# A change to a kernel

A Trainium2 kernel in raw Bass. Each change is traced through the code before it is run; then its result is given, and at the end why.

## The inputs

From the reference program:

~~~python
kernel_name = 'mk_gnn_preln_d2_gnn_r8_310ea3'
~~~

The reference program's inputs, by name, type and shape:

~~~text
x: float32 [6250, 64]
src: int32 [206250]
dst: int32 [206250]
L0_gnn_W1: float32 [64, 128]
L0_gnn_b1: float32 [128]
L0_gnn_W2: float32 [128, 128]
L0_gnn_b2: float32 [128]
L0_gnn_W3: float32 [128, 128]
L0_gnn_b3: float32 [128]
L0_gnn_W4: float32 [128, 64]
L0_gnn_b4: float32 [64]
L1_gnn_WM1: float32 [64, 128]
L1_gnn_bM1: float32 [128]
L1_gnn_WM2: float32 [128, 128]
L1_gnn_bM2: float32 [128]
L1_gnn_WM3: float32 [128, 64]
L1_gnn_bM3: float32 [64]
L1_gnn_WU1: float32 [128, 128]
L1_gnn_bU1: float32 [128]
L1_gnn_WU2: float32 [128, 128]
L1_gnn_bU2: float32 [128]
L1_gnn_WU3: float32 [128, 64]
L1_gnn_bU3: float32 [64]
~~~

## The kernel

This version passes the check below. Parts that the changes do not touch are left out, as marked.

~~~python
import numpy as np
import concourse.bass as bass
from concourse import mybir
from contextlib import ExitStack
FP32 = mybir.dt.float32
BF16 = mybir.dt.bfloat16
I32 = mybir.dt.int32
I16 = mybir.dt.int16
FP32R = mybir.dt.float32r
FP16 = mybir.dt.float16
U16 = mybir.dt.uint16
U8 = mybir.dt.uint8
# ... lines 13 to 16 left out
P = 128
N = 6250
E = 206250
F = 64
H = 128
NW = -(-N // P)
NCH = -(-E // P)
EP = (NCH + 1) * P
NPIV = -(-NCH // P)
FAR = 64 * P
RUN = 64
# ... lines 28 to 34 stand in the diff
GROUP = 32
GROUPS = P // GROUP
HOT_RING = 5
CNT_RING = 3
# ... lines 39 to 43 left out
STEP = 4
SPANS = [(0, 2), (2, 6)] + [(w, min(w + 2 * STEP, NW)) for w in range(6, NW, 2 * STEP)]
PIECE = 7
# ... lines 47 to 53 stand in the diff
    def sb(self, name, shape, dt=FP32):
        return self.ctx.enter_context(self.nc.sbuf_tensor(f"{self.tag}_{name}", shape, dt))
    def ps(self, name, shape, dt=FP32):
        return self.ctx.enter_context(self.nc.psum_tensor(f"{self.tag}_{name}", shape, dt))
    def sem(self, name):
        return self.sems.enter_context(self.nc.semaphore(f"{self.tag}_{name}"))
# ... lines 60 to 64 left out
    return max(g for g, first in enumerate(FIRST_PAIR) if first <= u)
# ... lines 66 to 80 left out
def build(nc, sems, dram, a, xres, sums, keys, seen_sums, ident, load_rest):
    with Phase(nc, "build", sems) as ph:
        sb = ph.sb
# ... lines 84 to 90 stand in the diff
        node = sb("node", [P, NW])
        node_half = sb("node_half", [P, NW])
        grid_lo = sb("grid_lo", [P, P], BF16)
        grid_a = sb("grid_a", [P, NA], BF16)
        ones = sb("ones", [P, P])
# ... lines 96 to 98 left out
        small_b = sb("small_b", [P, P], BF16)
# ... lines 100 to 110 left out
        rows = sb("rows", [P, NW, P], I16)
# ... lines 112 to 127 left out
        ps_out = [ph.ps(f"ps_out{i}", [P, 2, 256]) for i in range(2)]
# ... lines 129 to 167 left out
        with nc.Block() as block:
            @block.sync
            def _(sp):
# ... lines 171 to 179 left out
                for i in range(A_RING):
                    sp.wait_ge(stored[i], 16 * PIECES * len(range(i, NU, A_RING)))
            @block.gpsimd
            def _(pool):
# ... lines 184 to 186 left out
                nc.gpsimd.memset(ones[:, :], 1.0).then_inc(consts, 1)
# ... lines 188 to 190 left out
                nc.gpsimd.iota(grid_lo[:, :], [[1, P]], 0, 0, **kw).then_inc(consts, 1)
                nc.gpsimd.iota(grid_a[:, :], [[1, NA]], 0, 0, **kw).then_inc(consts, 1)
# ... lines 193 to 199 stand in the diff
                                                     bass.IndirectOffsetOnAxis(ap=row_i[:, w:w + 1], axis=0)
                                                     ).then_inc(rows_early if early else rows_in[g], 16)
                def gather_edges(g, lo, hi):
                    pool.wait_ge(starts_known, g + 1)
                    for w in range(lo, hi):
                        nc.gpsimd.indirect_dma_start(edges[:, w, :, :].rearrange("p e k -> p (e k)"), None, a["edges"],
                                                     bass.IndirectOffsetOnAxis(ap=start_i[:, w:w + 1], axis=0)
                                                     ).then_inc(edges_in[g], 16)
# ... lines 208 to 217 stand in the diff
                gather_rows(2, half, SPANS[2][1])
                gather_edges(2, *SPANS[2])
                for t in range(base(NU)):
                    for g in range(2, len(SPANS)):
                        lo, hi = SPANS[g]
# ... lines 223 to 232 left out
            def _(dve):
                v = nc.vector
                done = [0]
                def link(ins):
                    done[0] += 1
                    ins.then_inc(links, 1)
                    dve.wait_ge(links, done[0])
# ... lines 240 to 279 left out
                def match(hot, grid, k, width, u, c, n):
                    shape = [P, n, width // 2, 2]
# ... lines 282 to 350 left out
                for u in range(1, NU):
                    if u > 1:
                        chunk_hots(u, 0, P)
                    for q in range(GROUPS):
# ... lines 355 to 359 left out
                        for g in range(2, len(SPANS)):
                            if (u, q) == (FIRST_PAIR[g] - 1, 0):
                                find_keys(g)
                            if g >= 3 and (u, q) == (FIRST_PAIR[g] - 3, 0):
                                find_starts(g)
# ... lines 365 to 371 stand in the diff
                    act.wait_ge(counted, b + 1)
                    if u >= KEY_RING:
                        act.wait_ge(hot_ready, GROUPS * (u - KEY_RING + 1))
                    nc.scalar.activation(keys_t[:, u % KEY_RING, :, :, :], ps_key[b % CNT_RING][:, :, :, None].broadcast_to([P, 2, P, 2]),
                                         ACT.Identity).then_inc(keys_copied, 1)
                def copy_counts(u, k):
                    b = base(u) + k
                    if k == 0 and u >= A_RING:
                        act.wait_ge(stored[u % A_RING], 16 * PIECES * (u // A_RING))
# ... lines 381 to 442 left out
            def _(pe):
                def turn_keys(u, bank):
                    pe.wait_ge(keyed, group_of(u) + 1)
                    for k in range(2):
                        last = nc.tensor.transpose(ps_key[bank][:, k, :], keys[:, k, 2 * u:2 * u + 2, :].rearrange("p w e -> p (w e)"),
                                                   ident_b[:, :])
                    return last
                def count(u, k):
# ... lines 451 to 458 left out
                    for odd in range(2):
                        kind = (BF16, FP16)[odd]
                        for j, c in enumerate(d[odd::2]):
# ... lines 462 to 464 left out
                            for t in range(both(u)):
                                e = slice(t * RUN, (t + 1) * RUN)
                                last = nc.tensor.matmul(ps_cnt[b % CNT_RING][:, t, j * NW:(j + 1) * NW],
                                                        hot_lo[s % HOT_RING][e, c % GROUP, :].bitcast(kind),
                                                        hot_a[u % 2][e, c, 0:NW].bitcast(kind),
                                                        start=(c == d[0]), stop=(c == d[-1]))
                    last.then_inc(counted, 1)
# ... lines 472 to 478 stand in the diff
                                pe.wait_ge(part2, PIECES)
                                pe.wait_ge(tags, 5)
                            if u >= 2:
# ... lines 482 to 490 stand in the diff
                pe.wait_ge(piv_hot, 1)
                for j in range(NPIV):
                    last = nc.tensor.matmul(ps_hist, piv_lo[:, j, :], piv_hi[:, j, :], start=(j == 0), stop=(j == NPIV - 1))
                last.then_inc(hist_out, 1)
                pe.wait_ge(hist_ready, 1)
                nc.tensor.matmul(ps_row, tri[:, :], hist[:, :], start=True, stop=False)
                nc.tensor.matmul(ps_row, ones[:, :], hist_sum[:, :], start=False, stop=True).then_inc(ranked, 1)
                pe.wait_ge(consts, 9)
                turn_keys(0, 2).then_inc(first_turned, 1)
                def take_off(q, w, parts, last):
# ... lines 501 to 503 left out
                    ins.then_inc(last, 1)
# ... lines 505 to 514 left out
                for q, w in enumerate(sevenths):
# ... lines 516 to 518 left out
                    pe.wait_ge(part1, min(PIECES, q + PIECES - 1))
# ... lines 520 to 529 left out
                use(NU - 1, 0, both(NU - 1) * (NW + 1))
def counts_of(pattern):
    table, seen = [], {}
    for engine in pattern:
        seen[engine] = seen.get(engine, 0) + 1
        table.append((engine, seen[engine]))
    return table
RAW_RING = 4
WIDE_RING = 3
AHEAD = 2
EXPAND = counts_of([("dve", "act")[(e % PIECES) % 2] if e else "pool" for e in range(2 * BLOCKS * PIECES)])
def windows(b):
    return slice(4 * b, min(4 * b + 4, NW))
def columns(b):
    return slice(4 * b * P, min(4 * b + 4, NW) * P)
def net(nc, sems, dram, xres, sums, hT, keys, seen_sums, ident, W, Bc, left, out):
# ... lines 546 to 552 stand in the diff
        xT = sb("xT", [P, 512])
        h1_parts = sb("h1_parts", [P, 512], FP32R)
        wm_high = sb("wm_high", [P, H], I32)
        wm = [sb(f"wm{i}", [P, H], FP32R) for i in range(2)]
        hid = [sb(f"hid{i}", [P, 512]) for i in range(3)]
        high = sb("high", [P, 4, H], I32)
        mid = sb("mid", [P, 4, F])
        h1 = sb("h1", [P, 4, F])
        squares = sb("squares", [P, 4, F])
# ... lines 562 to 567 stand in the diff
        tally = sb("tally", [P, 4, NW])
        totals = sb("totals", [P, 2])
# ... lines 570 to 586 stand in the diff
            ph.sem("norm_" + n) for n in ("sum", "mean", "centre", "square", "sqsum", "root", "inverse", "done"))
        h1_high, h1_split, wm_ready = (ph.sem("p1_" + n) for n in ("h1_high", "h1_split", "wm_ready"))
        turned1, h1_copied, product_m1, relu_m1, product_m2, relu_m2, out_m3, y_ready, y_high, y_split = (
            ph.sem("p1_" + n) for n in ("turned", "h1_copied", "product_m1", "relu_m1", "product_m2", "relu_m2", "out_m3",
                                        "y_ready", "y_high", "y_split"))
# ... lines 592 to 598 stand in the diff
        checks = ph.sem("check_steps")
# ... lines 600 to 602 left out
        check_out = ph.sem("check_out")
        def pieces(number):
            return range(number * BLOCKS * PIECES, (number + 1) * BLOCKS * PIECES)
        chain = pieces(1)[1:PIECES]
# ... lines 607 to 612 stand in the diff
                eng.wait_ge(used, e - WIDE_RING + 1)
            n = nb(e)
            return issue(expanded[e % WIDE_RING][:, 0:n, :, :].rearrange("p w a d -> p (w a d)"),
                         raw[e % RAW_RING][:, 0:n, :, :].rearrange("p w a d -> p (w a d)"))
        def store(sp, b):
            w = windows(b)
            sp.wait_ge(r_ready, b + 1)
            sp.dma_start(out[:, w.start * F:w.stop * F].rearrange("p (w f) -> p w f", f=F), xres[:, w, :]).then_inc(stored, 16)
        with nc.Block() as block:
            @block.sync
            def _(sp):
                for e in range(2 * BLOCKS * PIECES):
                    if e >= RAW_RING:
                        engine, n = EXPAND[e - RAW_RING]
                        sp.wait_ge(grown[engine], n)
# ... lines 628 to 636 left out
                sp.wait_ge(stored, 16 * BLOCKS)
            @block.gpsimd
            def _(pool):
                nc.gpsimd.memset(ones[:, :], 1.0).then_inc(check_consts, 1)
                nc.gpsimd.iota(node[:, :], [[P, NW]], TAG, 1, allow_small_or_imprecise_dtypes=True).then_inc(check_consts, 1)
                done = [0]
                def link(ins):
# ... lines 644 to 651 stand in the diff
                    link(nc.gpsimd.tensor_scalar(source, keys[:, 1, w, :], 0.0, None, ALU.is_ge))
                    link(nc.gpsimd.tensor_tensor(inside, source, inside, ALU.mult))
                    link(nc.gpsimd.tensor_scalar(source, keys[:, 1, w, :], float(P), None, ALU.mult))
                    link(nc.gpsimd.tensor_tensor(source, source, keys[:, 0, w, :], ALU.add))
                    link(nc.gpsimd.tensor_tensor(source, source, inside, ALU.mult))
                    for half in (32, 16, 8, 4, 2):
                        link(nc.gpsimd.tensor_tensor(tagged[:, :, :, 0:half], tagged[:, :, :, 0:half], tagged[:, :, :, half:2 * half],
# ... lines 659 to 664 stand in the diff
                def grow(e):
                    expand(dve, v.tensor_copy, e).then_inc(grown["dve"], 1)
                v.memset(eps[:, :], 1e-5).then_inc(eps_set, 1)
                def split_weights():
                    twice = W["L1_gnn_WM1_twice"]
                    v.tensor_scalar(wm_high[:, :], twice[:, :].bitcast(I32), -4096, None, ALU.bitwise_and).then_inc(wm_ready, 1)
# ... lines 671 to 698 stand in the diff
                        n = w.stop - w.start
                        wide = [P, n, F]
                        def st(k):
                            return stats[:, k, 0:n, None].broadcast_to(wide)
                        if i == 0:
                            dve.wait_ge(used, PIECES * (b + 1))
                            if b:
# ... lines 706 to 714 stand in the diff
                                dve.wait_ge(y_split, b)
                            v.tensor_tensor(mid[:, 0:n, :], ps_f[:, 0:n, :], Bc["L0_gnn_b4"][:, None, :].broadcast_to(wide),
                                            ALU.add).then_inc(x1_half, 1)
                            dve.wait_ge(x1_half, b + 1)
                            v.tensor_tensor(xres[:, w, :], xres[:, w, :], mid[:, 0:n, :], ALU.add).then_inc(x1_ready, 1)
                            dve.wait_ge(x1_ready, b + 1)
                            v.tensor_reduce(stats[:, 0, 0:n], xres[:, w, :], AX.X, ALU.add).then_inc(n_sum, 1)
                            dve.wait_ge(n_sum, b + 1)
                            v.tensor_scalar(stats[:, 1, 0:n], stats[:, 0, 0:n], 1.0 / F, None, ALU.mult).then_inc(n_mean, 1)
# ... lines 724 to 726 left out
                            v.tensor_tensor(h1[:, 0:n, :], xres[:, w, :], st(1), ALU.subtract).then_inc(n_centre, 1)
                        if i == 2:
                            dve.wait_ge(n_square, b + 1)
                            v.tensor_reduce(stats[:, 2, 0:n], squares[:, 0:n, :], AX.X, ALU.add).then_inc(n_sqsum, 1)
# ... lines 731 to 783 left out
                def compare():
                    dve.wait_ge(tallied, PIECES)
                    dve.wait_ge(check_consts, 2)
                    v.scalar_tensor_tensor(tally[:, 2, :], tally[:, 0, :], float(TAG), tally[:, 1, :], ALU.mult, ALU.add).then_inc(checks, 1)
                    dve.wait_ge(checks, 1)
                    v.tensor_tensor(tally[:, 3, :], tally[:, 2, :], node[:, :], ALU.add).then_inc(checks, 1)
                    v.tensor_reduce(totals[:, 0:1], tally[:, 0, :], AX.X, ALU.add).then_inc(checks, 1)
                    dve.wait_ge(checks, 3)
                    v.tensor_tensor(tally[:, 2, :], tally[:, 3, :], seen_sums[:, :, 0], ALU.not_equal).then_inc(checks, 1)
                    dve.wait_ge(checks, 4)
                    v.tensor_reduce(totals[:, 1:2], tally[:, 2, :], AX.X, ALU.add).then_inc(checked, 1)
                def flag_rest():
                    dve.wait_ge(check_out, 1)
                    v.tensor_scalar(wrong[:, :], ps_check[0:1, 0:1], float(E), None, ALU.not_equal).then_inc(checks, 1)
                    dve.wait_ge(checks, 5)
                    v.scalar_tensor_tensor(left[:, :], ps_check[0:1, 1:2], 0.0, wrong[:, :], ALU.is_gt, ALU.max).then_inc(checks, 1)
                    dve.wait_ge(checks, 6)
                for e in [*pieces(0), *pieces(1)]:
                    if e + AHEAD < pieces(1).stop and EXPAND[e + AHEAD][0] == "dve" and e not in chain:
                        grow(e + AHEAD)
                    if e == 3:
                        split_weights()
                    if e == 2 * PIECES + 6:
                        compare()
                    if e == 4 * PIECES:
                        flag_rest()
                    b, i = e // PIECES - 1, e % PIECES
                    if b < BLOCKS:
                        stage1(b, i)
                    else:
                        stage2(b - BLOCKS, i)
                    if e == pieces(1)[PIECES - 1]:
# ... lines 816 to 821 left out
            def _(act):
                def grow(e):
                    expand(act, lambda to, x: nc.scalar.activation(to, x, ACT.Identity), e).then_inc(grown["act"], 1)
# ... lines 825 to 846 stand in the diff
                    w = windows(b)
                    n = w.stop - w.start
                    if i == 0:
                        act.wait_ge(product3, b + 1)
                        relu(hid[0][:, 0:n * P], ps_m[:, 0:n * P], "L0_gnn_b3", relu3)
# ... lines 852 to 874 left out
                for e in [*pieces(0), *pieces(1)]:
# ... lines 876 to 882 left out
                    if e in chain and EXPAND[e + AHEAD][0] == "act":
                        grow(e + AHEAD)
                for i in range(PIECES):
                    stage2(BLOCKS - 1, i)
            @block.tensor
# ... lines 888 to 931 stand in the diff
                    for k in range(PIECE):
                        c = i * PIECE + k
                        for ps, lo in ((ps_hi, 0), (ps_lo, H)):
                            last = nc.tensor.matmul(ps[(b + 1) % 2][:, 0:n * P], first[:, c, lo:lo + H],
                                                    expanded[e % WIDE_RING][:, 0:n, k, :], start=(c == 0), stop=(c == NW - 1))
                    last.then_inc(used, 1)
                def use2(e):
                    b, i = (e // PIECES) % BLOCKS, e % PIECES
                    engine, count = EXPAND[e]
                    pe.wait_ge(grown[engine], count)
                    if i == 0 and b < 2:
                        pe.wait_ge(x_ready, BLOCKS - 1 + b)
# ... lines 944 to 948 left out
                    for k in range(PIECE):
                        c = i * PIECE + k
                        last = nc.tensor.matmul(ps_hi[b % 2][:, 0:n * P], second[:, c, :], expanded[e % WIDE_RING][:, 0:n, k, :],
                                                start=(c == 0), stop=(c == NW - 1))
                    last.then_inc(used, 1)
                def stage1(b, i):
                    if 0 <= b < BLOCKS:
                        w = windows(b)
                        n = w.stop - w.start
                        if i == 0:
                            pe.wait_ge(x_ready, b + 1)
                            if b:
                                pe.wait_ge(relu_m2, b)
                            mm(ps_m[:, 0:n * P], W["L0_gnn_W3"][:, :], xT[:, 0:n * P]).then_inc(product3, 1)
                        if i == 1:
                            pe.wait_ge(relu3, b + 1)
                            if b:
                                pe.wait_ge(y_ready, b)
                            for j in range(n):
                                last = mm(ps_f[:, j, :], hid[0][:, j * P:(j + 1) * P], W["L0_gnn_W4"][:, :])
                            last.then_inc(out4, 1)
                            if b == 2:
                                pe.wait_ge(checked, 1)
                                mm(ps_check[:, :], ones[:, :], totals[:, :]).then_inc(check_out, 1)
                        if i == 4:
                            if b == 0:
                                pe.wait_ge(wm_ready, 3)
                            pe.wait_ge(n_done, b + 1)
                            if b:
                                pe.wait_ge(h1_copied, b)
                            for j in range(n):
                                last = nc.tensor.transpose(ps_t[0:F, j * P:(j + 1) * P], h1[:, j, :], ident[:, :])
                            last.then_inc(turned1, 1)
                        if i == 5:
                            pe.wait_ge(h1_split, b + 1)
                            for k in range(2):
                                last = nc.tensor.matmul(ps_m[:, 0:n * P], wm[k][:, :], h1_parts[:, 0:n * P], start=(k == 0), stop=(k == 1))
                            last.then_inc(product_m1, 1)
                        if i == 6:
                            pe.wait_ge(relu_m1, b + 1)
                            mm(ps_m[:, 0:n * P], W["L1_gnn_WM2"][:, :], hid[1][:, 0:n * P]).then_inc(product_m2, 1)
                    if i == 0 and 0 <= b - 1 < BLOCKS:
# ... lines 991 to 995 left out
                        for j in range(n):
                            last = mm(ps_f[:, j, :], hid[2][:, j * P:(j + 1) * P], W["L1_gnn_WM3"][:, :])
                        last.then_inc(out_m3, 1)
                def stage2(b, i):
# ... lines 1000 to 1011 left out
                    if i == 6:
# ... lines 1013 to 1015 left out
                        for j in range(n):
                            last = mm(ps_f[:, j, :], hid[1][:, j * P:(j + 1) * P], W["L1_gnn_WU3"][:, :])
# ... lines 1018 to 1032 left out
def general(nc, sems, a, ident, W, Bc, left, out):
    with Phase(nc, "any", sems) as ph:
        sb = ph.sb
# ... lines 1036 to 1039 left out
        parts64 = parts[:, :, :, :].rearrange("p w t f -> p (w t f)")[:, 0:NW * 3 * F].rearrange(
# ... lines 1041 to 1054 left out
        xT = sb("xT", [P, P])
        hid = [sb(f"hid{i}", [P, P]) for i in range(2)]
        ps_message = ph.ps("ps_message", [P, 3 * H])
        ps_out = [ph.ps(f"ps_out{i}", [P, 3 * H]) for i in range(2)]
        ps_t = ph.ps("ps_t", [P, P])
# ... lines 1060 to 1067 left out
        mlp_ready, turned, xt_ready, product, relued, last_out, finished = (
            ph.sem("mlp_" + n) for n in ("ready", "turned", "xt_ready", "product", "relued", "last_out", "finished"))
        h64, z64 = feat[:, :, 0:F], feat[:, :, F:H]
        sums = [(parts64, F, h64, True), (parts[:, :, :, :], H, feat[:, :, :], True), (parts64, F, z64, False)]
# ... lines 1072 to 1081 left out
        with nc.Block() as block:
# ... lines 1083 to 1107 left out
                def link(ins):
                    done[0] += 1
                    ins.then_inc(links, 1)
                    dve.wait_ge(links, done[0])
# ... lines 1112 to 1165 left out
                            link(v.tensor_tensor(rest[:, w, :], ps_f[:, 0:wide], Bc["L0_gnn_b2r"][:, :], ALU.add))
# ... lines 1167 to 1219 left out
            def _(pe):
                def add_columns(k):
                    p, width, acc, with_self = sums[k]
                    with pe.Fori(0, NCH) as i:
                        pe.wait_ge(hot_ready, i * 2 + (2 * k * NCH + 2))
                        for c in range(NW):
                            last = nc.tensor.matmul(parted(ps_message[:, 0:3 * width], width), src_hot[:, c, :], p[:, c, :, :],
# ... lines 1227 to 1233 left out
                def network(k):
                    h, width, hidden, last, wide = nets[k]
# ... lines 1236 to 1255 left out
_INS = ["x", "src", "dst",
# ... lines 1257 to 1259 left out
def gnn(nc, a, out):
    with ExitStack() as ctx:
        def sb(name, shape, dt=FP32):
            return ctx.enter_context(nc.sbuf_tensor(name, shape, dt))
        dram = {"counts": nc.dram_tensor("edge_counts", [PIECES, P, NW, PIECE * P], U8).ap()}
        left = sb("left", [1, 1], I32)
        ident = sb("identity", [P, P])
        xres = sb("xres", [P, NW, F])
        hT = sb("hT", [P, NW * P])
        sums = hT[:, NW * (P - FX):NW * P].rearrange("p (w f) -> p w f", f=FX)
        keys = sb("keys", [P, 2, 2 * NU, RUN], BF16)
# ... lines 1271 to 1288 stand in the diff
            def _(pool):
                kw = dict(allow_small_or_imprecise_dtypes=True)
# ... lines 1291 to 1293 left out
            def _(dve):
                dve.wait_ge(idx, 2)
                nc.vector.tensor_scalar(ident[:, :], ramp[:, :], lane[:, 0:1], None, ALU.is_equal).then_inc(idx, 1)
                dve.wait_ge(idx, 3)
        def load_rest(sp):
            def row(name):
                w = a[name].shape[0]
# ... lines 1301 to 1310 stand in the diff
                    sp.dma_start(Bc[name][:, :], a[name].rearrange("(f o) -> f o", o=1)).then_inc(loaded, 16)
            sp.dma_start(Bc["L0_gnn_b2r"][:, :], row("L0_gnn_b2")).then_inc(loaded, 16)
            sp.wait_ge(loaded, 16 * loads)
        build(nc, ctx, dram, a, xres, sums, keys, seen_sums, ident, load_rest)
        net(nc, ctx, dram, xres, sums, hT, keys, seen_sums, ident, W, Bc, left, out)
# ... lines 1316 to 1337 left out
~~~

## The check

Each version is built for the chip and then run in the instruction-level simulator with its race detector on. The run must end, and the outputs must be finite and agree with the reference within bounds. A version can fail by a data race, a semaphore race, a deadlock, NaN or inf, wrong values, a read of memory that it has not written, or a refusal by the build. The simulator fills memory that was never written with NaN and refuses most reads of bytes that still belong to an earlier tile.

## Change 1, to the kernel above

~~~diff
--- before.py
+++ after.py
@@ -28,7 +28,8 @@
 NU = -(-NW // 2)
 NA = NW + NW % 2
 FX = F + 1
-FXP = 196
+FT = F + 2
+FXP = 3 * FT
 TAG = 8192
 SMALLEST = 2.0 ** -9
 FP16_OF_BF16_ONE = 1.875
@@ -47,7 +48,7 @@
 PIECES = NW // PIECE
 BLOCKS = -(-NW // 4)
 FIRST_PAIR = [lo // 2 for lo, hi in SPANS]
-assert NW <= 49 and 2 * P * NU < FAR and NW % PIECE == 0
+assert 4 * 512 <= NW * (P - FX) and NW <= 49 and 2 * P * NU < FAR and NW % PIECE == 0
 class Phase:
     def __init__(self, nc, tag, sems):
         self.nc, self.tag, self.ctx, self.sems = nc, tag, ExitStack(), sems
@@ -84,7 +85,8 @@
         h64 = sums[:, :, 0:F]
         xin = xres[:, :, :]
         parts_pad = sb("parts_pad", [P, NW, FXP], BF16)
-        parts64 = parts_pad[:, :, 0:3 * FX].rearrange("p w (t f) -> p w t f", f=FX)
+        parts66 = parts_pad[:, :, :].rearrange("p w (t f) -> p w t f", f=FT)
+        parts64 = parts66[:, :, :, 1:F + 1]
         ramp = sb("ramp", [P, P])
         part = sb("part", [P, 1])
         node64 = sb("node64", [P, NW])
@@ -193,7 +195,7 @@
                 nc.gpsimd.memset(keys[:, :, NW:2 * NU, :], -1.0).then_inc(consts, 1)
                 nc.gpsimd.iota(tag_parts[:, 0, :], [[0, NW]], 0, 1, **kw).then_inc(tags, 1)
                 nc.gpsimd.iota(tag_parts[:, 1, :], [[P, NW]], TAG, 0, **kw).then_inc(tags, 1)
-                nc.gpsimd.memset(parts64[:, :, 2, F:FX], 0.0).then_inc(tags, 1)
+                nc.gpsimd.memset(parts66[:, :, 2, 0:FT:F + 1], 0.0).then_inc(tags, 1)
                 def gather_rows(g, lo, hi, early=False):
                     for w in range(lo, hi):
                         nc.gpsimd.indirect_dma_start(rows[:, w, :], None, a["dst_rows"],
@@ -208,10 +210,11 @@
                 pool.wait_ge(rows_known, 1)
                 gather_rows(0, *SPANS[0])
                 gather_rows(1, *SPANS[1])
+                gather_edges(0, *SPANS[0])
                 pool.wait_ge(tags, 3)
                 for t in range(2):
-                    nc.gpsimd.tensor_scalar(parts64[:, :, t, F], tag_parts[:, t, :], 1 / SMALLEST, None, ALU.mult).then_inc(tags, 1)
-                gather_edges(0, *SPANS[0])
+                    nc.gpsimd.tensor_scalar(parts66[:, :, t, 0:FT:F + 1], tag_parts[:, t, :, None].broadcast_to([P, NW, 2]), 1 / SMALLEST,
+                                            None, ALU.mult).then_inc(tags, 1)
                 half = SPANS[2][0] + STEP
                 gather_rows(2, SPANS[2][0], half, early=True)
                 gather_edges(1, *SPANS[1])
@@ -365,7 +368,8 @@
                 for u in range(NU - 3, NU):
                     total_pair(u)
                 dve.wait_ge(totalled, NU)
-                link(v.tensor_copy(seen_sums[:, :, :], sums[:, :, F:FX]))
+                v.tensor_copy(seen_sums[:, 0:NW:2, :], sums[:, 0:NW:2, 0:1])
+                link(v.tensor_copy(seen_sums[:, 1:NW:2, :], sums[:, 1:NW:2, F:FX]))
             @block.scalar
             def _(act):
                 def copy_keys(u, b):
@@ -472,7 +476,8 @@
                 def use(u, lo, hi):
                     for t in range(lo, hi):
                         w, c = 2 * u + t // (NW + 1), t % (NW + 1)
-                        to = ps_out[u % 2][:, w % 2, 0:3 * FX]
+                        to = ps_out[u % 2][:, w % 2, 0:3 * FX].rearrange("p (t f) -> p t f", f=FX)
+                        with_check = slice(w % 2, w % 2 + FX)
                         if t == 0:
                             pe.wait_ge(copied, base(u + 1))
                             if u == 0:
@@ -482,9 +487,9 @@
                                 pe.wait_ge(totalled, u - 1)
                         if c < NW:
                             last = nc.tensor.matmul(to, cnts[u % A_RING][:, w % 2, c, :],
-                                                    parts_pad[:, c, 0:3 * FX], start=(c == 0), stop=False)
+                                                    parts66[:, c, :, with_check], start=(c == 0), stop=False)
                         else:
-                            last = nc.tensor.matmul(to, small_b[:, :], parts_pad[:, w, 0:3 * FX],
+                            last = nc.tensor.matmul(to, small_b[:, :], parts66[:, w, :, with_check],
                                                     start=False, stop=True)
                         if c == NW:
                             last.then_inc(summed_out, 1)
@@ -546,7 +551,7 @@
     with Phase(nc, "net", sems) as ph:
         sb = ph.sb
         first = sb("first", [P, NW, 2 * H], FP32R)
-        h0 = sums[:, :, 0:F]
+        flat_sums = sums.rearrange("p w f -> p (w f)")
         second = sb("second", [P, NW, 2 * F], FP32R)
         raw = [sb(f"raw{i}", [P, 4, PIECE, P], U8) for i in range(RAW_RING)]
         expanded = [sb(f"wide{i}", [P, 4, PIECE, P], FP32R) for i in range(WIDE_RING)]
@@ -562,6 +567,8 @@
         stats = sb("stats", [P, 5, 4])
         eps = sb("eps", [P, 1])
         high_f = high[:, :, :].bitcast(FP32)
+        biased = [hT[:, i * 512:(i + 1) * 512].rearrange("p (w f) -> p w f", f=H) for i in range(2)]
+        cut = [hT[:, (2 + i) * 512:(3 + i) * 512].rearrange("p (w f) -> p w f", f=H) for i in range(2)]
         ones = sb("ones", [P, P])
         node = sb("node", [P, NW])
         tagged = sb("tagged", [P, 2, PIECE, RUN])
@@ -570,17 +577,19 @@
         wrong = sb("wrong", [1, 1])
         ps_hi = [ph.ps(f"ps_hi{i}", [P, 512]) for i in range(2)]
         ps_lo = [ph.ps(f"ps_lo{i}", [P, 512]) for i in range(2)]
-        ps_m = ph.ps("ps_m", [P, 512])
-        ps_t = ph.ps("ps_t", [P, 512])
+        ps_mt = ph.ps("ps_mt", [P, 2, 512])
+        ps_m, ps_t = ps_mt[:, 0, :], ps_mt[:, 1, :]
         ps_ft = ph.ps("ps_ft", [P, 512])
         ps_f = ps_ft[:, 0:4 * F].rearrange("p (w f) -> p w f", f=F)
-        ps_in = (ps_t, ps_ft)
+        ps_mid = (ps_hi[0], ps_lo[0])
         ps_check = ph.ps("ps_check", [P, 2])
         raw_in = [ph.sem(f"raw_in{i}") for i in range(RAW_RING)]
         grown = {e: ph.sem(f"grown_by_{e}") for e in ("act", "dve", "pool")}
         used = ph.sem("piece_used")
-        turned, xt_ready, product_a, relu_a, product_b, relu_b, back_out, split_done = (
-            ph.sem("mlp0_" + n) for n in ("turned", "xt_ready", "product_a", "relu_a", "product_b", "relu_b", "back_out", "split_done"))
+        turned, xt_ready, product_a, relu_a, product_b, biased_ready, cut_ready, high_done, split_done = (
+            ph.sem("mlp0_" + n) for n in ("turned", "xt_ready", "product_a", "relu_a", "product_b", "biased", "cut", "high_done",
+                                          "split_done"))
+        own_added = ph.sem("p1_own_added")
         x_half, x_ready, product3, relu3, out4, x1_half, x1_ready = (
             ph.sem("p1_" + n) for n in ("x_half", "x_ready", "product3", "relu3", "out4", "x1_half", "x1_ready"))
         n_sum, n_mean, n_centre, n_square, n_sqsum, n_root, n_inv, n_done = (
@@ -592,7 +601,6 @@
         z_half, z_ready, product_u1, relu_u1, product_u2, relu_u2, out_u3, r_half, r_ready = (
             ph.sem("p2_" + n) for n in ("z_half", "z_ready", "product_u1", "relu_u1", "product_u2", "relu_u2", "out_u3",
                                         "r_half", "r_ready"))
-        high_ready = ph.sem("high_ready")
         eps_set = ph.sem("eps_set")
         stored = ph.sem("result_stored")
         check_consts = ph.sem("check_constants")
@@ -607,6 +615,20 @@
         def nb(e):
             b = (e // PIECES) % BLOCKS
             return min(4, NW - 4 * b)
+        def halves(b):
+            n = windows(b).stop - windows(b).start
+            return n - n // 2, n // 2
+        def features_of(w, rows):
+            return flat_sums[:, w * FX + 1:w * FX + 1 + rows]
+        def half(b):
+            return slice(2 * P * (b % 2), 2 * P * (b % 2 + 1))
+        def slot(b, j):
+            at = (j % 2) * halves(b)[0] + j // 2
+            return slice(at * P, (at + 1) * P)
+        def own_tiles(e):
+            b, i = e // PIECES, e % PIECES
+            return [(j, (4 * b + j) % PIECE) for j in range(nb(e)) if (4 * b + j) // PIECE == i]
+        own_pieces = [e for e in pieces(0) if own_tiles(e)]
         def expand(eng, issue, e):
             eng.wait_ge(raw_in[e % RAW_RING], 16 * (e // RAW_RING + 1))
             if e >= WIDE_RING:
@@ -644,8 +666,17 @@
                     done[0] += 1
                     ins.then_inc(pool_steps, 1)
                     pool.wait_ge(pool_steps, done[0])
-                expand(pool, nc.gpsimd.tensor_copy, 0).then_inc(grown["pool"], 1)
-                for i in range(PIECES):
+                def add_own(b):
+                    for e in pieces(0)[b * PIECES:(b + 1) * PIECES]:
+                        if e not in own_pieces:
+                            continue
+                        engine, count = EXPAND[e]
+                        pool.wait_ge(grown[engine], count)
+                        for j, k in own_tiles(e):
+                            tile = expanded[e % WIDE_RING][:, j, k, :]
+                            last = nc.gpsimd.tensor_tensor(tile, tile, ident[:, :], ALU.add)
+                        last.then_inc(own_added, 1)
+                def tally_keys(i):
                     w = slice(i * PIECE, (i + 1) * PIECE)
                     inside, source = tagged[:, 0, :, :], tagged[:, 1, :, :]
                     nc.gpsimd.tensor_scalar(inside, keys[:, 1, w, :], float(NW), None, ALU.is_lt)
@@ -659,6 +690,16 @@
                                                      ALU.add))
                     nc.gpsimd.tensor_tensor(tally[:, 0:2, w], tagged[:, :, :, 0], tagged[:, :, :, 1], ALU.add).then_inc(tallied, 1)
                     pool.wait_ge(tallied, i + 1)
+                expand(pool, nc.gpsimd.tensor_copy, 0).then_inc(grown["pool"], 1)
+                for i in range(PIECES + 1):
+                    if i >= 4:
+                        add_own(i - 3)
+                    elif i == 0:
+                        add_own(0)
+                    if i < PIECES:
+                        tally_keys(i)
+                for b in range(5, BLOCKS):
+                    add_own(b)
             @block.vector
             def _(dve):
                 v = nc.vector
@@ -671,28 +712,29 @@
                     dve.wait_ge(wm_ready, 1)
                     v.tensor_copy(wm[0][:, :], wm_high[:, :].bitcast(FP32)).then_inc(wm_ready, 1)
                     v.tensor_tensor(wm[1][:, :], twice[:, :], wm_high[:, :].bitcast(FP32), ALU.subtract).then_inc(wm_ready, 1)
-                def copy0(b):
-                    n = (windows(b).stop - windows(b).start) * P
-                    dve.wait_ge(turned, b + 1)
-                    if b:
-                        dve.wait_ge(product_a, b)
-                    v.tensor_copy(xT[0:F, 0:n], ps_in[b % 2][0:F, 0:n]).then_inc(xt_ready, 1)
+                def bias0(b):
+                    n = windows(b).stop - windows(b).start
+                    dve.wait_ge(product_b, b + 1)
+                    if b >= 2:
+                        dve.wait_ge(split_done, b - 1)
+                    v.tensor_tensor(biased[b % 2][:, 0:n, :], ps_mid[b % 2][:, 0:n * P].rearrange("p (w f) -> p w f", f=H),
+                                    Bc["L0_gnn_b2r"][:, None, :].broadcast_to([P, n, H]), ALU.add).then_inc(biased_ready, 1)
+                    dve.wait_ge(biased_ready, b + 1)
+                    if b >= 2:
+                        dve.wait_ge(high_done, b - 1)
+                    v.tensor_scalar(cut[b % 2][:, 0:n, :].bitcast(I32), biased[b % 2][:, 0:n, :].bitcast(I32), -4096, None,
+                                    ALU.bitwise_and).then_inc(cut_ready, 1)
                 def split0(b):
                     w = windows(b)
                     n = w.stop - w.start
-                    ps = ps_lo[b % 2][:, 0:n * P].rearrange("p (w f) -> p w f", f=P)
-                    dve.wait_ge(back_out, b + 1)
-                    if b:
-                        dve.wait_ge(split_done, b)
-                    v.tensor_scalar(high[:, 0:n, :], ps.bitcast(I32), -4096, None, ALU.bitwise_and).then_inc(high_ready, 1)
-                    dve.wait_ge(high_ready, b + 1)
-                    v.tensor_copy(first[:, w, 0:H], high_f[:, 0:n, :])
-                    v.tensor_tensor(first[:, w, H:2 * H], ps, high_f[:, 0:n, :], ALU.subtract).then_inc(split_done, 1)
-                for s in range(BLOCKS + 3):
+                    dve.wait_ge(high_done, b + 1)
+                    v.scalar_tensor_tensor(first[:, w, H:2 * H], biased[b % 2][:, 0:n, :], 0.0, first[:, w, 0:H].bitcast(FP32),
+                                           ALU.max, ALU.subtract).then_inc(split_done, 1)
+                for s in range(BLOCKS + 1):
                     if s < BLOCKS:
-                        copy0(s)
-                    if 0 <= s - 3:
-                        split0(s - 3)
+                        bias0(s)
+                    if s:
+                        split0(s - 1)
                 def stage1(b, i):
                     if 0 <= b < BLOCKS:
                         w = windows(b)
@@ -706,9 +748,9 @@
                                 dve.wait_ge(product3, b)
                             else:
                                 dve.wait_ge(product_a, BLOCKS)
-                            v.tensor_tensor(xT[:, 0:n * P], ps_hi[(b + 1) % 2][:, 0:n * P], hT[:, columns(b)], ALU.add).then_inc(x_half, 1)
+                            v.tensor_copy(xT[:, 0:n * P], ps_lo[(b + 1) % 2][:, 0:n * P]).then_inc(x_half, 1)
                             dve.wait_ge(x_half, b + 1)
-                            v.tensor_tensor(xT[:, 0:n * P], xT[:, 0:n * P], ps_lo[(b + 1) % 2][:, 0:n * P], ALU.add).then_inc(x_ready, 1)
+                            v.tensor_tensor(xT[:, 0:n * P], xT[:, 0:n * P], ps_hi[(b + 1) % 2][:, 0:n * P], ALU.add).then_inc(x_ready, 1)
                         if i == 1:
                             dve.wait_ge(out4, b + 1)
                             if b:
@@ -825,22 +867,36 @@
                 def relu(to, ps, name, done):
                     nc.scalar.activation(to, ps, ACT.Relu, bias=Bc[name][:, 0:1]).then_inc(done, 1)
                 act.wait_ge(eps_set, 1)
+                def copy0(b):
+                    at = slice(half(b).start, half(b).start + halves(b)[0] * P)
+                    rows = P if halves(b)[1] else F
+                    act.wait_ge(turned, b + 1)
+                    if b >= 2:
+                        act.wait_ge(product_a, b - 1)
+                    nc.scalar.activation(xT[0:rows, at], ps_ft[0:rows, at], ACT.Identity).then_inc(xt_ready, 1)
+                def relu0(b):
+                    first_n, second_n = halves(b)
+                    act.wait_ge(product_a, b + 1)
+                    if b >= 2:
+                        act.wait_ge(product_b, b - 1)
+                    banks = 2 if second_n else 1
+                    n = first_n * P
+                    relu(hid[b % 2][:, 0:banks * n].rearrange("p (t n) -> p t n", t=banks),
+                         ps_mt[:, 0:banks, half(b).start:half(b).start + n], "L0_gnn_b1", relu_a)
+                def high0(b):
+                    w = windows(b)
+                    act.wait_ge(cut_ready, b + 1)
+                    nc.scalar.activation(first[:, w, 0:H], cut[b % 2][:, 0:w.stop - w.start, :], ACT.Relu).then_inc(high_done, 1)
                 for s in range(BLOCKS + 2):
-                    b = s - 1
-                    if 0 <= b < BLOCKS:
-                        n = (windows(b).stop - windows(b).start) * P
-                        act.wait_ge(product_a, b + 1)
-                        if b >= 2:
-                            act.wait_ge(product_b, b - 1)
-                        relu(hid[b % 2][:, 0:n], ps_m[:, 0:n], "L0_gnn_b1", relu_a)
-                    b = s - 2
-                    if 0 <= b < BLOCKS:
-                        n = (windows(b).stop - windows(b).start) * P
-                        act.wait_ge(product_b, b + 1)
-                        relu(hT[:, columns(b)], ps_hi[b % 2][:, 0:n], "L0_gnn_b2", relu_b)
-                for e in pieces(0)[0:AHEAD]:
-                    if EXPAND[e][0] == "act":
-                        grow(e)
+                    if s < BLOCKS:
+                        copy0(s)
+                    if 0 <= s - 1 < BLOCKS:
+                        relu0(s - 1)
+                    if s == BLOCKS + 1:
+                        grow(1)
+                    if 0 <= s - 2:
+                        high0(s - 2)
+                assert [e for e in pieces(0)[0:AHEAD] if EXPAND[e][0] == "act"] == [1]
                 def stage1(b, i):
                     if not 0 <= b < BLOCKS:
                         return
@@ -888,44 +944,49 @@
             def _(pe):
                 def mm(*args, **kw):
                     return nc.tensor.matmul(*args, start=True, stop=True)
-                for s in range(BLOCKS + 3):
-                    b = s
-                    if b < BLOCKS:
-                        if b >= 2:
-                            pe.wait_ge(xt_ready, b - 1)
-                        for j, w in enumerate(range(windows(b).start, windows(b).stop)):
-                            last = nc.tensor.transpose(ps_in[b % 2][0:F, j * P:(j + 1) * P], h0[:, w, :], ident[:, :])
-                        last.then_inc(turned, 1)
-                    b = s - 1
-                    if 0 <= b < BLOCKS:
-                        n = (windows(b).stop - windows(b).start) * P
-                        pe.wait_ge(xt_ready, b + 1)
-                        if b:
-                            pe.wait_ge(relu_a, b)
-                        mm(ps_m[:, 0:n], W["L0_gnn_W1"][:, :], xT[0:F, 0:n]).then_inc(product_a, 1)
-                    b = s - 2
-                    if 0 <= b < BLOCKS:
-                        n = (windows(b).stop - windows(b).start) * P
-                        pe.wait_ge(relu_a, b + 1)
-                        if b >= 2:
-                            pe.wait_ge(relu_b, b - 1)
-                        mm(ps_hi[b % 2][:, 0:n], W["L0_gnn_W2"][:, :], hid[b % 2][:, 0:n]).then_inc(product_b, 1)
-                    b = s - 3
-                    if 0 <= b < BLOCKS:
-                        pe.wait_ge(relu_b, b + 1)
-                        if b >= 2:
-                            pe.wait_ge(split_done, b - 1)
-                        for j, w in enumerate(range(windows(b).start, windows(b).stop)):
-                            last = nc.tensor.transpose(ps_lo[b % 2][:, j * P:(j + 1) * P], hT[:, w * P:(w + 1) * P], ident[:, :])
-                        last.then_inc(back_out, 1)
+                def turn0(b):
+                    n = windows(b).stop - windows(b).start
+                    if b >= 2:
+                        pe.wait_ge(xt_ready, b - 1)
+                    for j in range(0, n, 2):
+                        rows, at = min(2, n - j) * F, half(b).start + j // 2 * P
+                        last = nc.tensor.transpose(ps_ft[0:rows, at:at + P], features_of(4 * b + j, rows), ident[:, :])
+                    last.then_inc(turned, 1)
+                def layer0(b):
+                    at = half(b).start
+                    pe.wait_ge(xt_ready, b + 1)
+                    if b >= 2:
+                        pe.wait_ge(relu_a, b - 1)
+                    for t, n in enumerate(halves(b)):
+                        if n:
+                            e = slice(t * F, (t + 1) * F)
+                            last = mm(ps_mt[:, t, at:at + n * P], W["L0_gnn_W1_twice"][e, :], xT[e, at:at + n * P])
+                    last.then_inc(product_a, 1)
+                def nodes0(b):
+                    pe.wait_ge(relu_a, b + 1)
+                    if b >= 2:
+                        pe.wait_ge(biased_ready, b - 1)
+                    for j in range(windows(b).stop - windows(b).start):
+                        last = mm(ps_mid[b % 2][:, j * P:(j + 1) * P], hid[b % 2][:, slot(b, j)], W["L0_gnn_W2"][:, :])
+                    last.then_inc(product_b, 1)
+                for s in range(BLOCKS + 2):
+                    if s < BLOCKS:
+                        turn0(s)
+                    if 0 <= s - 1 < BLOCKS:
+                        layer0(s - 1)
+                    if 0 <= s - 2:
+                        nodes0(s - 2)
                 def use1(e):
                     b, i = (e // PIECES) % BLOCKS, e % PIECES
                     engine, count = EXPAND[e]
-                    pe.wait_ge(grown[engine], count)
+                    if e in own_pieces:
+                        pe.wait_ge(own_added, own_pieces.index(e) + 1)
+                    else:
+                        pe.wait_ge(grown[engine], count)
                     if b == 0:
-                        pe.wait_ge(split_done, max(BLOCKS - 1, -(-(i + 1) * PIECE // 4)))
+                        pe.wait_ge(split_done, -(-(i + 1) * PIECE // 4))
                     if i == 0 and b == 1:
-                        pe.wait_ge(relu_b, BLOCKS)
+                        pe.wait_ge(biased_ready, BLOCKS)
                     if i == 0 and b >= 2:
                         pe.wait_ge(x_ready, b - 1)
                     n = nb(e)
@@ -1271,18 +1332,21 @@
         seen_sums = sb("seen_sums", [P, NW, 1])
         W, Bc = {}, {}
         ROWS = ("L0_gnn_b4", "L1_gnn_bM3", "L1_gnn_bU3")
+        TWICE = ("L0_gnn_W1", "L1_gnn_WM1")
         for name in _INS[3:]:
             if a[name].shape.__len__() == 2:
-                W[name] = sb("w_" + name, list(a[name].shape))
-                if name == "L1_gnn_WM1":
-                    W["L1_gnn_WM1_twice"] = sb("w_twice", [P, H])
+                if name in TWICE:
+                    W[name + "_twice"] = sb("w_twice_" + name, [P, H])
+                    W[name] = W[name + "_twice"][0:F, :]
+                else:
+                    W[name] = sb("w_" + name, list(a[name].shape))
             elif name in ROWS:
                 Bc[name] = sb("b_" + name, [P, a[name].shape[0]])
             else:
                 Bc[name] = sb("b_" + name, [a[name].shape[0], 1])
         Bc["L0_gnn_b2r"] = sb("b_L0_gnn_b2r", [P, H])
         loaded = ctx.enter_context(nc.semaphore("weights_loaded"))
-        loads = len(_INS) - 3 + 1 + 2
+        loads = len(_INS) - 3 + 1 + len(TWICE)
         idx = ctx.enter_context(nc.semaphore("index_ready"))
         with nc.sbuf_tensor("eye_ramp", [P, P], FP32) as ramp, nc.sbuf_tensor("eye_lane", [P, 1], FP32) as lane, nc.Block() as block:
             @block.gpsimd
@@ -1301,10 +1365,11 @@
                 return a[name].rearrange("(o f) -> o f", o=1).broadcast_to([P, w])
             for name in _INS[3:]:
                 if name in W:
-                    sp.dma_start(W[name][:, :], a[name]).then_inc(loaded, 16)
-                    if name == "L1_gnn_WM1":
+                    if name in TWICE:
                         for half in range(2):
-                            sp.dma_start(W["L1_gnn_WM1_twice"][half * F:(half + 1) * F, :], a[name]).then_inc(loaded, 16)
+                            sp.dma_start(W[name + "_twice"][half * F:(half + 1) * F, :], a[name]).then_inc(loaded, 16)
+                    else:
+                        sp.dma_start(W[name][:, :], a[name]).then_inc(loaded, 16)
                 elif name in ROWS:
                     sp.dma_start(Bc[name][:, :], row(name)).then_inc(loaded, 16)
                 else:
~~~

### Trace

1. Hunks in order.
- Constants: `FT = 66`, `FXP = 198`, and an assert 2048 <= 49*63 = 3087.
- build: `parts66`, and `parts64` moved to columns 1:65.
- Pool in build: zero memset and tag writes go to columns 0 and 65; `gather_edges(0)` is issued earlier.
- `seen_sums` copied in two strided halves.
- `use`: moving operand `parts66[:, c, :, with_check]`.
- net: `flat_sums`, and `biased`/`cut` inside `hT`; `ps_mt` spans two banks; `ps_mid`; new semaphores; helpers `halves`, `features_of`, `half`, `slot`, `own_tiles`.
- Pool in net: `add_own` and a reordered tally loop.
- DVE: `bias0`/`split0`, and stage1 x without `hT`.
- ACT: `copy0`/`relu0`/`high0`/`grow(1)`.
- PE: `turn0`/`layer0`/`nodes0`, and new waits in `use1`.
- gnn: `TWICE` weights and their loads.

2. Sizes: NW = 49, NU = 25, PIECES = 7, BLOCKS = 13, FX = 65. `0:FT:F + 1` is 0:66:65, giving indices 0 and 65, count 2, which matches the broadcast [P, 49, 2]. An even window takes columns 0:65 (tag, then features); an odd one takes 1:66 (features, then tag). `sums[:, 0:NW:2, 0:1]` and `sums[:, 1:NW:2, F:FX]` pick exactly the tag columns. The first copy has no increment, but the linked second follows it on DVE, whose queue the Trainium skill's PSUM page calls strict FIFO. `tags` reaches 2+1+2 = 5 and PE waits for 5.

3. Is `features_of` contiguous over a pair? For w even, w*65+1 .. w*65+64 are the features of w, and w*65+65 = (w+1)*65 starts the features of w+1. With 128 columns that is both windows. For b = 12: 48*65+1 = 3121, ending at 3184 < 3185. In bounds.

4. Aliases: `biased` takes hT columns 0:1024, `cut` takes 1024:2048, and `sums` starts at 3087. They are disjoint. Each `cut` and `biased` slot is written before it is read, and reuse waits on `high_done` and `split_done` of block b-2. `first` high is written by ACT, and `split0` waits `high_done >= b+1`. Closed.

5. Weights: the loads are (len(_INS)-3) names plus one extra for each of two TWICE names plus b2r, which equals `len(_INS) - 3 + 1 + len(TWICE)`. Both halves of the W1 tile are written, so `[64:128]` is legal to read in `layer0`. SBUF falls by 512 B for weights and grows by 196 B for parts.

6. Layout through layer0: b = 0 has halves (2, 2). Bank 0 of `ps_mt` takes windows j = 0, 2 and bank 1 takes j = 1, 3, so the two row tiles write different banks. `hid` slots are j=0→0, j=1→2, j=2→1, j=3→3, matching the (t n) copy. b = 12 has halves (1, 0), one bank, and `rows = F`. The values line up.

7. PSUM bank timing: `turn0(b)` waits only for `xt_ready >= b-1`, meaning copy0(b-2). For b = 1 it has no wait and writes `ps_ft` columns 256:512 while ACT may read columns 0:256 in `copy0(0)`. The whole of `ps_ft` is one 2 KiB bank. `layer0(1)` against `relu0(0)` has the same shape on `ps_mt` banks 0 and 1. The Trainium skill's PSUM page says a different address in the same bank and quadrant still collides on silicon. The bytes are disjoint, so whether this is reported depends on the detector and on overlap. It stays a possible fault.

8. Identity addition: `own_tiles` for e in pieces(0) yields (j, (4b+j)%7) where (4b+j)//7 == i. The tile `expanded[e % 3][:, j, k, :]` is the diagonal block of the counts. PE waits `own_added` for these pieces, Pool waits `grown` first, and slot reuse waits `used`. The data order is sound, which leaves progress to check.

9. Pool order in net: piece 0 expanded, then `for i in range(PIECES + 1)`: i=0 add_own(0), tally 0; i=1..3 tally 1, 2, 3; i=4 add_own(1), tally 4; i=5 add_own(2), tally 5; i=6 add_own(3), tally 6; i=7 add_own(4). So `tallied` reaches 7 only after add_own(3) has been issued and its waits met.

10. What does add_own(3) wait for? Block 3 covers windows 12, 13, 14, 15, where 12//7 = 13//7 = 1 and 14//7 = 15//7 = 2. The own pieces are e = 21+1 = 22 and e = 21+2 = 23. EXPAND: 22%7 = 1 gives "act"; 23%7 = 2 gives "dve". Hence Pool executes `pool.wait_ge(grown["dve"], count)` with the count that includes piece 23.

11. When does DVE grow piece 23? The unchanged loop issues `grow(e + AHEAD)` at loop e = 21. In the same loop, `if e == 2 * PIECES + 6: compare()` fires at e = 20, one trip earlier. At e = 20, e+AHEAD = 22 belongs to ACT, so DVE grows nothing there. `compare()` begins `dve.wait_ge(tallied, PIECES)`, that is 7.

12. Could something else satisfy either wait? `grown["dve"]` is raised only by DVE's own `grow`, one per dve piece, so it stops at the count through piece 21 (21%7 = 0, dve, grown at e = 19). `tallied` is raised only by `tally_keys`, once each, so it stands at 6. Pool waits for DVE's piece 23, while DVE waits for Pool's tally 6. Before the change Pool's tally loop had no `grown` wait, so this cycle is new.

13. Is the earlier part free of a stop? add_own(1) needs windows 4..7: pieces e = 7 (windows 4, 5, 6) and 8 (window 7), grown at loop trips 5 and 6. add_own(2) needs windows 8..11 in piece 1, e = 15, grown by ACT ahead of trip 20. Neither depends on `compare`, so the run reaches the cycle at trip 20. The left-out ACT lines cannot raise the DVE counter.

14. Weighing: the cycle in steps 9 to 12 holds on every schedule and does not depend on timing. The shared-bank halves of step 7 come earlier in time but are only a possible report. The layout, weights, aliases and checksum columns trace clean. The forecast is that the run stops with DVE in `compare` and Pool in `add_own(3)`, and the other engines behind them.

Verdict before the run: it deadlocks (chance of passing: 4 in 100).

### Result

The version failed with a data race.

~~~text
PsumBankConflict: PSUM bank conflict (core 0): Activation READ(net_ps_ft) and the earlier PE WRITE(net_ps_ft) both use PSUM bank 6, partitions 0-31, and nothing orders them: the earlier instruction is PE instruction #8826 and engine Activation is only synchronized with PE instructions through #8824.
Prior Instruction I-13240 :  PE Matmult out=[dt.float32@net_ps_ft_set+384:[[512, 128], [1, 128]]] in=[dt.float32@identity_set:[[128, 128], [1, 128]], dt.float32@hT_set+3478:[[6272, 128], [1, 128]]] start_tensor_calc=True stop_tensor_calc=True is_transpose=True tile_size=(128, 128) tile_position=(0, 0)  update:S[net_mlp0_turned]++1
Current Instruction I-12721 : ACT Activation wait:S[net_mlp0_turned]>=1 out=[dt.float32@net_xT_set:[[512, 128], [1, 256]]] in=[dt.float32@net_ps_ft_set:[[512, 128], [1, 256]], 0, 1, 0] func=ActivationFunctionType.Identity  update:S[net_mlp0_xt_ready]++1
~~~

## Trying a fix

Step 7 found it: `turn0(1)`, the PE write at `ps_ft+384`, shares PSUM bank 6 with the Activation read in `copy0(0)`. `layer0` against `relu0` repeats it on `ps_mt`. Each write must wait for the preceding block's read. Steps 9 to 12 give a separate deadlock, mended too.

~~~diff
--- before.py
+++ after.py
@@ -693,10 +693,10 @@
                 expand(pool, nc.gpsimd.tensor_copy, 0).then_inc(grown["pool"], 1)
                 for i in range(PIECES + 1):
-                    if i >= 4:
-                        add_own(i - 3)
-                    elif i == 0:
+                    if i == 0:
                         add_own(0)
                     if i < PIECES:
                         tally_keys(i)
+                    if i >= 4:
+                        add_own(i - 3)
                 for b in range(5, BLOCKS):
                     add_own(b)
@@ -947,6 +947,6 @@
                 def turn0(b):
                     n = windows(b).stop - windows(b).start
-                    if b >= 2:
-                        pe.wait_ge(xt_ready, b - 1)
+                    if b:
+                        pe.wait_ge(xt_ready, b)
                     for j in range(0, n, 2):
                         rows, at = min(2, n - j) * F, half(b).start + j // 2 * P
@@ -956,6 +956,6 @@
                     at = half(b).start
                     pe.wait_ge(xt_ready, b + 1)
-                    if b >= 2:
-                        pe.wait_ge(relu_a, b - 1)
+                    if b:
+                        pe.wait_ge(relu_a, b)
                     for t, n in enumerate(halves(b)):
                         if n:
~~~

`turn0(b)` now follows `copy0(b-1)`, and `layer0(b)` follows `relu0(b-1)`; both reads stand in earlier ACT trips, so no cycle arises. Tally 6 now precedes `add_own(3)`, and `add_own(2)` needs only piece 15, so `compare()` can pass and DVE can grow piece 23. The remaining risk is a fault in the left-out stages, such as the reuse of `hT`, or a numerical bound; the printed waits otherwise close. Chance of passing: 77 in 100.

The patched version passed the check.

The run bears out that ordering each block's PE write behind the previous block's ACT read clears the race, and it ends without a deadlock; it was not run on a chip. The patch cures both faults. It gives up the overlap of `turn0(b)` with `copy0(b-1)` and of `layer0(b)` with `relu0(b-1)`, so the two PSUM halves no longer buy any. No run tested the Pool reordering or either wait alone.

## Why change 1 failed

The deciding rule is in the message and in the Trainium skill's PSUM page: order engines by bank and quadrant, not by address. That page measures wrong reads at disjoint columns, so accesses that overlap in time can harm a chip as well. Before the change, `ps_in = (ps_t, ps_ft)` gave alternate blocks separate banks, and the PE write to the single `ps_m` waited `relu_a >= b`.

The trace in hindsight. Step 7 found the pair and the missing wait, then left it: "whether this is reported depends on the detector and on overlap". The check asks whether anything orders the accesses. From the printed waits nothing does, on any schedule, and `copy0(0)` comes long before `compare()`. Step 14 therefore wrongly ranked it as "only a possible report" below the later cycle. The wait that step 7 states for `turn0(b)` leaves the same gap between `turn0(2)` and `copy0(1)`, since it is only `xt_ready >= 1`.

The recount upholds the deadlock of steps 9 to 12. The failing run did not reach it, since the race ended that run first. The patched version does not have it: tally 6 is issued before `add_own(3)`, so `compare()` no longer depends on piece 23.

To carry over. When a double buffer moves from two PSUM tensors to two halves of one, check that something orders any two engines' accesses to the two halves, reads and writes alike, whenever both halves fall in one 2 KiB bank and the accesses share a 32-partition quadrant. Rank a missing order between two engines in one PSUM bank and quadrant by when the pair is first issued, not by whether the bytes overlap.
